# A change to a kernel

A Trainium2 kernel in Tile for eight cores. Each change is traced through the code before it is run; then its result is given, and at the end why.

## The inputs

From the reference program:

~~~python
kernel_name = 'mk_cond_seq_d1_seqx_r4_8a4a62'
~~~

The reference program's inputs, by name, type and shape, before any split over the cores:

~~~text
x: bfloat16 [16, 256, 256]
cond_1024: bfloat16 [16, 256]
L0_cond_adaln_mamba_w: bfloat16 [256, 768]
L0_cond_adaln_mamba_b: bfloat16 [768]
L0_cond_adaln_mlp_w: bfloat16 [256, 768]
L0_cond_adaln_mlp_b: bfloat16 [768]
L0_cond_mlp_w1: bfloat16 [256, 512]
L0_cond_mlp_w2: bfloat16 [256, 512]
L0_cond_mlp_w3: bfloat16 [512, 256]
L0_cond_fwd_in_w: bfloat16 [256, 1024]
L0_cond_fwd_xproj_w: bfloat16 [512, 640]
L0_cond_fwd_dt_bias: bfloat16 [512]
L0_cond_fwd_A_log: bfloat16 [512, 64]
L0_cond_fwd_D: bfloat16 [512]
L0_cond_fwd_out_w: bfloat16 [512, 256]
L0_cond_bwd_in_w: bfloat16 [256, 1024]
L0_cond_bwd_xproj_w: bfloat16 [512, 640]
L0_cond_bwd_dt_bias: bfloat16 [512]
L0_cond_bwd_A_log: bfloat16 [512, 64]
L0_cond_bwd_D: bfloat16 [512]
L0_cond_bwd_out_w: bfloat16 [512, 256]
~~~

## The kernel

This version passes the check below.

~~~python
from concourse import mybir
BF = mybir.dt.bfloat16
F32 = mybir.dt.float32
ALU = mybir.AluOpType
ACTF = mybir.ActivationFunctionType
ENG = mybir.EngineType
EPS = 1e-5
PRE = "L0_cond_"
DIRS = ("fwd", "bwd")
T = 512
L = 256
TC = 8
def input_shard_spec():
    ax = ("core_a", "core_b", "hbm")
    return {"x": (ax, None, None), "cond_1024": (ax, None)}
def kernel(tc, ins, outs):
    nc = tc.nc
    W = {k[len(PRE):]: v[:] for k, v in ins.items() if k.startswith(PRE)}
    x, cond, out = ins["x"][:], ins["cond_1024"][:], outs[0][:]
    with tc.sbuf_pool(name="const", bufs=1) as cp:
        IJ = cp.tile([128, 3, 128], BF, name="IJ")
        M32 = cp.tile([128, 32], BF, name="M32")
        M64 = cp.tile([128, 64], BF, name="M64")
        ones = cp.tile([1, 128], BF, name="ones")
        nc.gpsimd.memset(IJ[:], 0.0)
        def diag(ap, n, base, step):
            nc.gpsimd.affine_select(out=ap, in_=ap, pattern=[[step, n]], compare_op=ALU.not_equal, fill=1.0, base=base, channel_multiplier=1)
        diag(IJ[:, 0, :], 128, 0, -1)
        diag(IJ[:, 1, 0:64], 64, -63, 1)
        diag(IJ[:, 1, 64:128], 64, -127, 1)
        diag(IJ[:, 2, 64:128], 64, 0, -1)
        diag(IJ[:, 2, 0:64], 64, -64, -1)
        nc.gpsimd.memset(M32[:], 0.0)
        for l in range(4):
            diag(M32[:], 32, -32 * l, -1)
        nc.gpsimd.memset(M64[:], 0.0)
        for l in range(2):
            diag(M64[:], 64, -64 * l, -1)
        nc.gpsimd.memset(ones[:], 1.0)
        mhalf = cp.tile([128, 4], F32, name="mhalf")
        nc.gpsimd.memset(mhalf[:], -0.5)
        xt = cp.tile([128, 4, 256], BF, name="xt")
        ow, dD = {}, {}
        xs, sz, dtX, Ut, Ax, dcb, yg, ysb, CT, bc = {}, {}, {}, {}, {}, {}, {}, {}, {}, {}
        for d in DIRS:
            xs[d] = cp.tile([128, 4, T], BF, name=f"xs_{d}")
            sz[d] = cp.tile([128, 4, T], BF, name=f"sz_{d}")
            dtX[d] = cp.tile([128, 8, L], BF, name=f"dtX_{d}")
            Ut[d] = cp.tile([128, 4, 512], BF, name=f"Ut_{d}")
            Ax[d] = cp.tile([128, 2, 8, 64], BF, name=f"Ax_{d}")
            dcb[d] = cp.tile([128, 4, 64], BF, name=f"dcb_{d}")
            CT[d] = cp.tile([128, L], BF, name=f"CT_{d}")
            bc[d] = cp.tile([128, 4, 128], BF, name=f"bc_{d}")
            ysb[d] = cp.tile([128, 4, 512], BF, name=f"ysb_{d}")
            dD[d] = cp.tile([128, 4, 128], BF, name=f"dD_{d}")
            ow[d] = cp.tile([128, 4, 256], BF, name=f"ow_{d}")
        g1 = cp.tile([128, 256], F32, name="g1")
        g2 = cp.tile([128, 256], F32, name="g2")
        m2 = cp.tile([128, 4, 2], F32, name="m2")
        def layernorm(pool, src, name):
            st = pool.tile([128, 4, 6], F32, name=f"st_{name}")
            mv = pool.tile([128, 4, 2], F32, name=f"mv_{name}")
            rs = pool.tile([128, 4], F32, name=f"rs_{name}")
            xn = pool.tile([128, 4, 256], BF, name=f"xn_{name}")
            for k in range(4):
                nc.vector.bn_stats(out=st[:, k, :], in_=src[:, k, :])
                nc.vector.bn_aggr(out=mv[:, k, :], in_=st[:, k, :])
            nc.vector.tensor_scalar(out=rs[:], in0=mv[:, :, 1], scalar1=EPS, scalar2=None, op0=ALU.add)
            nc.gpsimd.tensor_tensor(out=rs[:], in0=rs[:], in1=mhalf[:], op=ALU.pow)
            for k in range(4):
                nc.vector.tensor_scalar(out=xn[:, k, :], in0=src[:, k, :], scalar1=mv[:, k, 0:1], scalar2=rs[:, k:k + 1], op0=ALU.subtract, op1=ALU.mult)
            return xn
        CH = [1, 2, 2, 2, 4, 4, 4, 4] + [TC] * 29
        CT0 = [1 + sum(CH[:c]) for c in range(len(CH))]
        CHUNK = [0] + [c for c, n in enumerate(CH) for _ in range(n)]
        GN = [min(8, 16 // n) for n in CH]
        NB = [32 // g for g in GN]
        END = [sum(NB[:c + 1]) for c in range(len(CH))]
        ORDER = [(c, f, g0, r) for c, n in enumerate(CH) for f in range(2) for g0 in range(0, 8, GN[c]) for r in range(2)]
        Bx, E, A, Y, H, TMP, Cx = {}, {}, {}, {}, {}, {}, {}
        with (
            tc.sbuf_pool(name="early", bufs=1) as ep,
            tc.psum_pool(name="psA", bufs=2) as psA,
            tc.manual_schedule(engines={ENG.PE, ENG.DVE, ENG.Activation, ENG.Pool}),
        ):
            emitted = 0
            def make_B(d, tb, h, lo, hi, eng):
                if lo == 0:
                    Bx[d, tb, h] = ep.tile([128, 32, 64], BF, name=f"Bx_{d}", bufs=2)
                n = hi - lo
                eng.tensor_tensor(out=Bx[d, tb, h][:, lo:hi], in0=bc[d][:, tb, 0:64].unsqueeze(1).to_broadcast([128, n, 64]), in1=M64[:, 32 * h + lo:32 * h + hi].unsqueeze(2).to_broadcast([128, n, 64]), op=ALU.mult)
            def put_C(d, tb, h):
                view = Cx[d, h][:].rearrange("p (t s) -> p t s", s=65)[:, :, 32 * h]
                t0 = tb * 64 + h * 32
                nc.gpsimd.tensor_copy(out=view, in_=CT[d][:, t0:t0 + 32])
            def make_E(d, c, eng):
                e = E[d, c] = ep.tile([128, 8, TC, 32], BF, name=f"E_{d}", bufs=2)
                n, t0 = CH[c], CT0[c]
                eng.tensor_tensor(out=e[:, :, 0:n], in0=dtX[d][:, :, t0:t0 + n].unsqueeze(3).to_broadcast([128, 8, n, 32]), in1=M32[:].unsqueeze(1).unsqueeze(1).to_broadcast([128, 8, n, 32]), op=ALU.mult)
            def bank():
                nonlocal emitted
                if emitted >= len(ORDER):
                    return
                c, f, g0, r = ORDER[emitted]
                emitted += 1
                d, n = DIRS[f], CH[c]
                G = GN[c]
                if g0 == 0 and r == 0:
                    A[d, c] = ep.tile([128, TC, 512], BF, name=f"A_{d}", bufs=3)
                ag = psA.tile([128, 512], F32, name="arg")
                R = slice(r * 64, r * 64 + 64)
                for g in range(G):
                    for b in range(2):
                        nc.tensor.matmul(ag[b * 64:b * 64 + 64, g * 32 * n:(g + 1) * 32 * n], lhsT=Ax[d][R, b, g0 + g, :], rhs=E[d, c][R, g0 + g, 0:n].rearrange("p t e -> p (t e)"), start=True, stop=True)
                o = A[d, c][:, 0:n].rearrange("p t (g r e) -> p g t r e", g=8, r=2)[:, g0:g0 + G, :, r, :]
                nc.scalar.activation(out=o, in_=ag[:, 0:G * n * 32].rearrange("p (g t e) -> p g t e", g=G, t=n), func=ACTF.Exp, scale=-1.0)
                if g0 + G == 8 and r == 1 and c + 2 < len(CH):
                    make_E(d, c + 2, nc.gpsimd)
            adw, inx, inz, xpw, alog, dtb, Dk, adT, adr, hT, dtbf = {}, {}, {}, {}, {}, {}, {}, {}, {}, {}, {}
            for s in ("mamba", "mlp"):
                adw[s] = ep.tile([128, 2, 768], BF, name=f"adw_{s}")
                adT[s] = ep.tile([128, 4], BF, name=f"adT_{s}")
                adr[s] = ep.tile([1, 256], BF, name=f"adr_{s}")
            for d in DIRS:
                inz[d] = ep.tile([128, 2, 512], BF, name=f"inz_{d}")
                xpw[d] = ep.tile([128, 4, 640], BF, name=f"xpw_{d}")
                hT[d] = ep.tile([128, 2, 4, 2, 64], BF, name=f"hT_{d}")
                Dk[d] = ep.tile([128, 4], BF, name=f"Dk_{d}")
            cT = ep.tile([128, 2, 2], BF, name="cT")
            cB = ep.tile([128, 2, 2, 64], BF, name="cB")
            S = ep.tile([128, 2, 2, 128], BF, name="S")
            u, dt = sz, ysb
            def modvec(ps, s, m):
                for c in range(4):
                    o = ps[:, 2 * c:2 * c + 2]
                    for k in range(2):
                        nc.tensor.matmul(o, lhsT=adw[s][:, k, c * 128:(c + 1) * 128], rhs=cT[:, k, :], start=(k == 0), stop=(k == 1))
                pv = ps[:, 0:8].rearrange("p (c b) -> p c b", c=4)
                nc.vector.tensor_tensor(out=m[:], in0=pv, in1=adT[s][:].unsqueeze(2).to_broadcast([128, 4, 2]), op=ALU.add)
                nc.vector.tensor_scalar(out=m[:, 2:4, :], in0=m[:, 2:4, :], scalar1=1.0, scalar2=None, op0=ALU.add)
            def gate(s, g):
                ps = psA.tile([128, 512], F32, name="arg")
                for k in range(2):
                    nc.tensor.matmul(ps[:, :256], lhsT=cB[:, k].rearrange("p b i -> p (b i)"), rhs=adw[s][:, k, 512:768], start=(k == 0), stop=False)
                nc.tensor.matmul(ps[:, :256], lhsT=ones[:], rhs=adr[s][:], start=False, stop=True)
                nc.scalar.activation(out=g[:], in_=ps[:, :256], func=ACTF.Copy)
            def zproj(d, m):
                ps = psA.tile([128, 512], F32, name="arg")
                for k in range(2):
                    nc.tensor.matmul(ps[:], lhsT=inz[d][:, k, m * 128:(m + 1) * 128], rhs=hT[d][:, k].rearrange("p a b t -> p (a b t)"), start=(k == 0), stop=(k == 1))
                nc.scalar.activation(out=sz[d][:, m, :], in_=ps[:], func=ACTF.Copy)
            def permute_rest(d, dg):
                ps = psA.tile([128, 512], F32, name="arg")
                tok = dt[d][:, dg, :].rearrange("p (k b i) -> p k b i", k=4, b=2)
                for jj in range(2):
                    for b in range(2):
                        nc.tensor.matmul(ps[:, jj * 192:(jj + 1) * 192], lhsT=S[:, jj, b, :], rhs=tok[:, 1:4, 1 - b, :], start=(b == 0), stop=(b == 1))
                nc.scalar.activation(out=dtX[d][:, 2 * dg:2 * dg + 2, 64:256], in_=ps[:, 0:384].rearrange("p (g t) -> p g t", g=2), func=ACTF.Copy)
            def c_state(ps, d, lo, hi):
                n = (hi - lo) * 64
                for b in range(2):
                    for k in range(4):
                        nc.tensor.matmul(ps[b * 64:(b + 1) * 64, 0:n], lhsT=xpw[d][:, k, 576:640], rhs=xs[d][:, k, :].rearrange("p (k b i) -> p k b i", k=4, b=2)[:, lo:hi, 1 - b, :], start=(k == 0), stop=(k == 3))
                return CT[d][:, lo * 64:hi * 64], ps[:, 0:n]
            def c_rest(d):
                o, i_ = c_state(psA.tile([128, 512], F32, name="arg"), d, 1, 4)
                nc.scalar.activation(out=o, in_=i_, func=ACTF.Copy)
            def u_tok(ps, d, tb):
                for m in range(4):
                    nc.tensor.matmul(ps[:, m * 128:(m + 1) * 128], lhsT=u[d][:, m, tb * 128:(tb + 1) * 128], rhs=IJ[:, 0, :], start=True, stop=True)
            def u_rest(d, tb):
                ps = psA.tile([128, 512], F32, name="arg")
                u_tok(ps, d, tb)
                nc.scalar.activation(out=Ut[d][:, tb, :], in_=ps[:], func=ACTF.Copy)
            with (
                tc.sbuf_pool(name="pre", bufs=1) as pp,
                tc.psum_pool(name="psP", bufs=6) as ps0,
            ):
                def misc():
                    return ps0.tile([128, 512], F32, name="misc")
                def load(eng, dst, src):
                    eng.dma_start(out=dst, in_=src)
                def kp(w):
                    return w.rearrange("(k p) n -> p k n", p=128)
                c2 = pp.tile([2, 256], BF, name="c2")
                for d in DIRS:
                    inx[d] = pp.tile([128, 2, 512], BF, name=f"inx_{d}")
                    alog[d] = pp.tile([128, 4, 64], BF, name=f"alog_{d}")
                    dtb[d] = pp.tile([128, 4], BF, name=f"dtb_{d}")
                load(nc.scalar, c2[:], cond)
                load(nc.sync, xt[0:64], x[1].rearrange("(k p) d -> p k d", p=64))
                load(nc.scalar, xt[64:128], x[0].rearrange("(k p) d -> p k d", p=64))
                load(nc.sync, adw["mamba"][:], kp(W["adaln_mamba_w"]))
                load(nc.scalar, adT["mamba"][:], W["adaln_mamba_b"][0:512].rearrange("(k p) -> p k", p=128))
                for d in DIRS:
                    load(nc.sync, alog[d][:], kp(W[f"{d}_A_log"]))
                for d in DIRS:
                    load(nc.sync, inx[d][:], kp(W[f"{d}_in_w"][:, 0:512]))
                for d in DIRS:
                    load(nc.scalar, dtb[d][:], W[f"{d}_dt_bias"].rearrange("(k p) -> p k", p=128))
                for d in DIRS:
                    load(nc.sync, xpw[d][:], kp(W[f"{d}_xproj_w"]))
                for d in DIRS:
                    load(nc.sync, inz[d][:], kp(W[f"{d}_in_w"][:, 512:1024]))
                load(nc.sync, adw["mlp"][:], kp(W["adaln_mlp_w"]))
                for s in ("mamba", "mlp"):
                    load(nc.sync, adr[s][:], W[f"adaln_{s}_b"][512:768].unsqueeze(0))
                load(nc.sync, adT["mlp"][:], W["adaln_mlp_b"][0:512].rearrange("(k p) -> p k", p=128))
                for d in DIRS:
                    load(nc.sync, Dk[d][:], W[f"{d}_D"].rearrange("(k p) -> p k", p=128))
                for d in DIRS:
                    load(nc.sync, ow[d][:], kp(W[f"{d}_out_w"]))
                wz = ysb["fwd"][:, 0, :]
                nc.vector.memset(wz, 0.0)
                def warm(n, cols=512):
                    ps = misc()
                    for _ in range(n):
                        nc.tensor.matmul(ps[:, 0:cols], lhsT=wz[:, 0:128], rhs=wz[:, 0:cols], start=True, stop=True)
                warm(8)
                st = pp.tile([128, 4, 6], F32, name="st")
                mv = pp.tile([128, 4, 2], F32, name="mv")
                rs = pp.tile([128, 4], F32, name="rs")
                xn = pp.tile([128, 4, 256], BF, name="xn")
                nc.gpsimd.memset(S[:], 0.0)
                for jj in range(2):
                    for b in range(2):
                        nc.gpsimd.tensor_copy(out=S[:, jj, b, :].rearrange("p (r c e) -> p r c e", r=2, c=2)[:, :, b, :], in_=IJ[:, 0, jj * 64:jj * 64 + 64].rearrange("p (r e) -> p r e", r=2))
                ps = misc()
                for k in range(2):
                    nc.tensor.matmul(ps[:, 2 * k:2 * k + 2], lhsT=c2[:, k * 128:(k + 1) * 128], rhs=IJ[0:2, 2, 64:66], start=True, stop=True)
                for bp in range(2):
                    nc.vector.tensor_copy(out=cT[:, :, bp], in_=ps[:, 0:4].rearrange("p (k b) -> p k b", k=2)[:, :, 1 - bp])
                for k in range(4):
                    nc.vector.bn_stats(out=st[:, k, :], in_=xt[:, k, :])
                    nc.vector.bn_aggr(out=mv[:, k, :], in_=st[:, k, :])
                nc.vector.tensor_scalar(out=rs[:], in0=mv[:, :, 1], scalar1=EPS, scalar2=None, op0=ALU.add)
                nc.gpsimd.tensor_tensor(out=rs[:], in0=rs[:], in1=mhalf[:], op=ALU.pow)
                m1 = pp.tile([128, 4, 2], F32, name="m1")
                modvec(misc(), "mamba", m1)
                for k in range(4):
                    nc.vector.tensor_scalar(out=xn[:, k, :], in0=xt[:, k, :], scalar1=mv[:, k, 0:1], scalar2=rs[:, k:k + 1], op0=ALU.subtract, op1=ALU.mult)
                Ae = {d: pp.tile([128, 4, 64], BF, name=f"Ae_{d}") for d in DIRS}
                for d in DIRS:
                    nc.scalar.activation(out=Ae[d][:], in_=alog[d][:], func=ACTF.Exp)
                nc.scalar.preload_act_table(ACTF.Silu)
                warm(6)
                def spread_A(d):
                    for b in range(2):
                        ps = misc()
                        for jj in range(2):
                            nc.tensor.matmul(ps[:, jj * 256:(jj + 1) * 256], lhsT=S[:, jj, b, :], rhs=Ae[d][:].rearrange("p g s -> p (g s)"), start=True, stop=True)
                        nc.scalar.activation(out=Ax[d][:, b].rearrange("p (g j) s -> p j g s", j=2), in_=ps[:].rearrange("p (j g s) -> p j g s", j=2, g=4), func=ACTF.Copy)
                for f, d in enumerate(DIRS):
                    for dm in range(2):
                        ps = misc()
                        for tb in range(4):
                            o = (tb, 3 - tb)[f]
                            nc.tensor.matmul(ps[:, o * 128:(o + 1) * 128], lhsT=xn[:, tb, dm * 128:(dm + 1) * 128], rhs=IJ[:, f, :], start=True, stop=True)
                        for bp in range(2):
                            o = hT[d][:, dm, :, bp, :]
                            i_ = ps[:].rearrange("p (k b i) -> p k b i", k=4, b=2)[:, :, bp, :]
                            if bp == 0:
                                nc.vector.tensor_scalar(out=o, in0=i_, scalar1=m1[:, 2 + dm, bp:bp + 1], scalar2=m1[:, dm, bp:bp + 1], op0=ALU.mult, op1=ALU.add)
                            else:
                                nc.scalar.activation(out=o, in_=i_, func=ACTF.Identity, scale=m1[:, 2 + dm, bp:bp + 1], bias=m1[:, dm, bp:bp + 1])
                warm(3)
                for d in DIRS:
                    for m in range(4):
                        ps = misc()
                        for k in range(2):
                            nc.tensor.matmul(ps[:], lhsT=inx[d][:, k, m * 128:(m + 1) * 128], rhs=hT[d][:, k].rearrange("p a b t -> p (a b t)"), start=(k == 0), stop=(k == 1))
                        nc.scalar.activation(out=xs[d][:, m, :], in_=ps[:], func=ACTF.Silu)
                for d in DIRS:
                    dtbf[d] = pp.tile([128, 4], F32, name=f"dtbf_{d}")
                    nc.vector.tensor_copy(out=dtbf[d][:], in_=dtb[d][:])
                for d in DIRS:
                    for h in range(2):
                        Cx[d, h] = ep.tile([128, 32 * 65], BF, name=f"Cx_{d}{h}")
                        nc.gpsimd.memset(Cx[d, h][:], 0.0)
                def xproj(d, o, m, lo, hi):
                    for k in range(4):
                        nc.tensor.matmul(o, lhsT=xpw[d][:, k, m * 128:(m + 1) * 128], rhs=xs[d][:, k, lo:hi], start=(k == 0), stop=(k == 3))
                def soft(d, m, lo, hi, i_):
                    nc.scalar.activation(out=dt[d][:, m, lo:hi], in_=i_, func=ACTF.Softplus, bias=dtbf[d][:, m:m + 1])
                def bc_tok(d, lo, hi):
                    ps = misc()
                    for tb in range(lo, hi):
                        for k in range(4):
                            nc.tensor.matmul(ps[:, tb * 128:(tb + 1) * 128], lhsT=xs[d][:, k, tb * 128:(tb + 1) * 128], rhs=xpw[d][:, k, 512:640], start=(k == 0), stop=(k == 3))
                    nc.vector.tensor_copy(out=bc[d][:, lo:hi].rearrange("p a b -> p (a b)"), in_=ps[:, lo * 128:hi * 128])
                def permute0(d):
                    ps = misc()
                    for g in range(8):
                        tok = dt[d][:, g // 2, 0:128].rearrange("p (b i) -> p b i", b=2)
                        for b in range(2):
                            nc.tensor.matmul(ps[:, g * 64:(g + 1) * 64], lhsT=S[:, g % 2, b, :], rhs=tok[:, 1 - b, :], start=(b == 0), stop=(b == 1))
                    nc.vector.tensor_copy(out=dtX[d][:, :, 0:64], in_=ps[:].rearrange("p (g t) -> p g t", g=8))
                for d in DIRS:
                    ps = misc()
                    for m in range(4):
                        xproj(d, ps[:, m * 128:(m + 1) * 128], m, 0, 128)
                    for m in range(4):
                        soft(d, m, 0, 128, ps[:, m * 128:(m + 1) * 128])
                    nc.vector.tensor_tensor(out=u[d][:, :, 0:128], in0=dt[d][:, :, 0:128], in1=xs[d][:, :, 0:128], op=ALU.mult)
                for d in DIRS:
                    for m in range(4):
                        ps = misc()
                        xproj(d, ps[:, 0:384], m, 128, 512)
                        soft(d, m, 128, 512, ps[:, 0:384])
                    permute0(d)
                    make_E(d, 0, nc.vector)
                    bc_tok(d, 0, 1)
                    make_B(d, 0, 0, 0, 8, nc.vector)
                    ps = misc()
                    u_tok(ps, d, 0)
                    nc.vector.tensor_copy(out=Ut[d][:, 0, :], in_=ps[:])
                    spread_A(d)
                for d in DIRS:
                    make_E(d, 1, nc.vector)
                for _ in range(END[0]):
                    bank()
                for d in DIRS:
                    o, i_ = c_state(misc(), d, 0, 1)
                    nc.vector.tensor_copy(out=o, in_=i_)
                    put_C(d, 0, 0)
                for _ in range(NB[1]):
                    bank()
                for d in DIRS:
                    make_B(d, 0, 0, 8, 32, nc.gpsimd)
                for d in DIRS:
                    bc_tok(d, 1, 4)
                    prod = pp.tile([128, 4, 64], F32, name="prod")
                    cb = pp.tile([128, 4], F32, name="cb")
                    nc.vector.tensor_tensor(out=prod[:], in0=bc[d][:, :, 0:64], in1=bc[d][:, :, 64:128], op=ALU.mult)
                    nc.vector.tensor_reduce(out=cb[:], in_=prod[:], axis=mybir.AxisListType.X, op=ALU.add)
                    nc.vector.tensor_tensor(out=dcb[d][:], in0=M64[:].unsqueeze(1).to_broadcast([128, 4, 64]), in1=cb[:].unsqueeze(2).to_broadcast([128, 4, 64]), op=ALU.mult)
                for d in DIRS:
                    nc.vector.tensor_tensor(out=u[d][:, :, 128:512], in0=dt[d][:, :, 128:512], in1=xs[d][:, :, 128:512], op=ALU.mult)
            with (
                tc.sbuf_pool(name="scan", bufs=1, reuse_waits="tile") as sp,
                tc.psum_pool(name="psS", bufs=2, reuse_waits="tile") as ps1,
            ):
                def outer(d, t):
                    H[d, t] = ps1.tile([128, 512], F32, name=f"H_{d}")
                    tb, tt = divmod(t, 64)
                    h, i = divmod(tt, 32)
                    for b in range(2):
                        q = slice((1 - b) * 64, (1 - b) * 64 + 64)
                        nc.tensor.matmul(H[d, t][b * 64:b * 64 + 64, :], lhsT=Bx[d, tb, h][q, i, :], rhs=Ut[d][q, tb, :], start=True, stop=(t == 0))
                def cbterm(tb):
                    for f, d in enumerate(DIRS):
                        Y[d, tb] = ps1.tile([128, 512], F32, name=f"Y_{d}", bufs=1)
                        for b in range(2):
                            q = slice((1 - b) * 64, (1 - b) * 64 + 64)
                            p = b ^ f
                            nc.tensor.matmul(Y[d, tb][p * 64:p * 64 + 64, :], lhsT=dcb[d][q, tb, :], rhs=Ut[d][q, tb, :], start=True, stop=False)
                def cterm(t, b):
                    tb, tt = divmod(t, 64)
                    h, i = divmod(tt, 32)
                    q = slice(b * 64, b * 64 + 64)
                    for f, d in enumerate(DIRS):
                        p = b ^ f
                        nc.tensor.matmul(Y[d, tb][p * 64:p * 64 + 64, :], lhsT=Cx[d, h][q, i * 64:(i + 1) * 64], rhs=TMP[d, t][q, :], start=False, stop=(tt == 63))
                    if b == 1:
                        return
                    if tt == 63:
                        for d in DIRS:
                            nc.scalar.activation(out=ysb[d][:, tb, :], in_=Y[d, tb][:], func=ACTF.Copy)
                    if tt % 32 == 31 and tb + 1 < 4:
                        for d in DIRS:
                            make_B(d, tb + 1, h, 0, 32, nc.gpsimd)
                            put_C(d, tb + 1, h)
                LEAD = 4
                for t in (1, 0):
                    for d in DIRS:
                        outer(d, t)
                pend = [(t, b) for t in range(1, L) for b in (1, 0)]
                hold = 10
                def drain(t):
                    nonlocal hold
                    if hold > 0:
                        hold -= 1
                        if hold == 4:
                            cbterm(pend[0][0] // 64)
                        return
                    for _ in range(2 if pend and pend[0][0] < t - 1 else 1):
                        if not pend or pend[0][0] >= t:
                            return
                        ct, b = pend.pop(0)
                        cterm(ct, b)
                        if ct % 64 == 63 and b == 0:
                            hold = 8
                            return
                def late_pool():
                    for d in DIRS:
                        put_C(d, 0, 1)
                        make_B(d, 0, 1, 0, 32, nc.gpsimd)
                def late_misc():
                    nc.gpsimd.tensor_copy(out=cB[:], in_=cT[:].unsqueeze(3).to_broadcast([128, 2, 2, 64]))
                    for d in DIRS:
                        nc.gpsimd.tensor_tensor(out=dD[d][:], in0=IJ[:, 0:1, :].to_broadcast([128, 4, 128]), in1=Dk[d][:].unsqueeze(2).to_broadcast([128, 4, 128]), op=ALU.mult)
                def modvec2():
                    modvec(psA.tile([128, 512], F32, name="arg"), "mlp", m2)
                jobs = [(12 + 2 * (4 * f + m), permute_rest, (d, m)) for f, d in enumerate(DIRS) for m in range(4)]
                jobs += [(28, c_rest, (d,)) for d in DIRS]
                jobs += [(32 + 6 * tb, u_rest, (d, tb)) for tb in range(1, 4) for d in DIRS]
                jobs += [(66 + 4 * (4 * f + m), zproj, (d, m)) for f, d in enumerate(DIRS) for m in range(4)]
                jobs += [(120, modvec2, ()), (132, gate, ("mamba", g1)), (136, gate, ("mlp", g2))]
                silu_done = False
                last = 0
                for t in range(1, L):
                    if t == 14:
                        late_pool()
                    if t == 100:
                        late_misc()
                    for f, d in enumerate(DIRS):
                        tmp = TMP[d, t] = sp.tile([128, 512], BF, name=f"tmp_{d}", bufs=8)
                        c = CHUNK[t]
                        i = t - CT0[c]
                        nc.vector.tensor_tensor(out=tmp[:], in0=H[d, t - 1][:], in1=A[d, c][:, i, :], op=ALU.mult)
                        if t + 1 < L:
                            if t + 2 < L:
                                outer(d, t + 1)
                            for b in range(2):
                                q = slice(b * 64, b * 64 + 64)
                                nc.tensor.matmul(H[d, t][q, :], lhsT=IJ[q, 0, b * 64:b * 64 + 64], rhs=tmp[q, :], start=False, stop=True)
                        if jobs and jobs[0][0] <= t and 2 * t + f >= last + 3 and hold == 0:
                            last = 2 * t + f
                            _, fn, args = jobs.pop(0)
                            fn(*args)
                            continue
                        drain(t)
                        goal = END[c] + (NB[c + 1] * (2 * i + f + 1) // (2 * CH[c]) if c + 1 < len(CH) else 0)
                        pair = emitted < len(ORDER) and ORDER[emitted][3] == f
                        for _ in range(2 if emitted < goal + LEAD else pair):
                            if emitted < len(ORDER) and ORDER[emitted][0] <= CHUNK[t - 1] + 2:
                                bank()
                        if emitted == len(ORDER) and not silu_done:
                            silu_done = True
                            for e in DIRS:
                                nc.scalar.activation(out=sz[e][:], in_=sz[e][:], func=ACTF.Silu)
                while pend:
                    drain(L + 1)
        with (
            tc.sbuf_pool(name="tail", bufs=1, reuse_waits="tile") as tp,
            tc.psum_pool(name="psT", bufs=6, reuse_waits="tile") as ps2,
        ):
            def tmisc():
                return ps2.tile([128, 512], F32, name="tmisc")
            w1 = tp.tile([128, 2, 512], BF, name="w1")
            w2 = tp.tile([128, 2, 512], BF, name="w2")
            w3 = tp.tile([128, 4, 256], BF, name="w3")
            nc.sync.dma_start(out=w1[:], in_=W["mlp_w1"].rearrange("(k p) n -> p k n", p=128))
            nc.sync.dma_start(out=w2[:], in_=W["mlp_w2"].rearrange("(k p) n -> p k n", p=128))
            nc.sync.dma_start(out=w3[:], in_=W["mlp_w3"].rearrange("(k p) n -> p k n", p=128))
            for f, d in enumerate(DIRS):
                yg[d] = tp.tile([128, 4, T], BF, name=f"yg_{d}")
                for tb in range(4):
                    ps = tmisc()
                    for dg in range(4):
                        o = ps[:, dg * 128:(dg + 1) * 128]
                        nc.tensor.matmul(o, lhsT=ysb[d][:, tb, dg * 128:(dg + 1) * 128], rhs=IJ[:, (2, 0)[f], :], start=True, stop=False)
                        nc.tensor.matmul(o, lhsT=dD[d][:, dg, :], rhs=xs[d][:, dg, tb * 128:(tb + 1) * 128], start=False, stop=True)
                    s = slice(tb * 128, (tb + 1) * 128)
                    nc.vector.tensor_tensor(out=yg[d][:, :, s], in0=ps[:].rearrange("p (g t) -> p g t", g=4), in1=sz[d][:, :, s], op=ALU.mult)
            ob = tp.tile([128, 4, 256], BF, name="ob")
            for k in range(4):
                ps = tmisc()
                for dg in range(4):
                    nc.tensor.matmul(ps[:, :256], lhsT=yg["bwd"][:, dg, k * 128:(k + 1) * 128], rhs=ow["bwd"][:, dg, :], start=(dg == 0), stop=(dg == 3))
                nc.vector.tensor_copy(out=ob[:, k, :], in_=ps[:, :256])
            x1 = tp.tile([128, 4, 256], F32, name="x1")
            for k in range(4):
                ps = tmisc()
                nc.tensor.matmul(ps[:, :256], lhsT=IJ[:, 1, :], rhs=ob[:, 3 - k, :], start=True, stop=False)
                for dg in range(4):
                    nc.tensor.matmul(ps[:, :256], lhsT=yg["fwd"][:, dg, k * 128:(k + 1) * 128], rhs=ow["fwd"][:, dg, :], start=False, stop=(dg == 3))
                nc.vector.tensor_tensor(out=x1[:, k, :], in0=ps[:, :256], in1=g1[:], op=ALU.mult)
                nc.vector.tensor_tensor(out=x1[:, k, :], in0=x1[:, k, :], in1=xt[:, k, :], op=ALU.add)
            xn2 = layernorm(tp, x1, "ln2")
            h2T = tp.tile([128, 2, 4, 128], BF, name="h2T")
            for dm in range(2):
                ps = tmisc()
                for tb in range(4):
                    nc.tensor.matmul(ps[:, tb * 128:(tb + 1) * 128], lhsT=xn2[:, tb, dm * 128:(dm + 1) * 128], rhs=IJ[:, 0, :], start=True, stop=True)
                for bp in range(2):
                    s = slice(bp * 64, bp * 64 + 64)
                    nc.vector.tensor_scalar(out=h2T[:, dm, :, s], in0=ps[:].rearrange("p (k t) -> p k t", k=4)[:, :, s], scalar1=m2[:, 2 + dm, bp:bp + 1], scalar2=m2[:, dm, bp:bp + 1], op0=ALU.mult, op1=ALU.add)
            gT = tp.tile([128, 4, T], BF, name="gT")
            for m in range(4):
                p1 = tmisc()
                for k in range(2):
                    nc.tensor.matmul(p1[:], lhsT=w1[:, k, m * 128:(m + 1) * 128], rhs=h2T[:, k].rearrange("p a b -> p (a b)"), start=(k == 0), stop=(k == 1))
                sg1 = tp.tile([128, T], BF, name="sg1", bufs=2)
                nc.scalar.activation(out=sg1[:], in_=p1[:], func=ACTF.Silu)
                p2 = tmisc()
                for k in range(2):
                    nc.tensor.matmul(p2[:], lhsT=w2[:, k, m * 128:(m + 1) * 128], rhs=h2T[:, k].rearrange("p a b -> p (a b)"), start=(k == 0), stop=(k == 1))
                nc.vector.tensor_tensor(out=gT[:, m, :], in0=p2[:], in1=sg1[:], op=ALU.mult)
            fin = tp.tile([128, 4, 256], BF, name="fin")
            for k in range(4):
                ps = tmisc()
                for m in range(4):
                    nc.tensor.matmul(ps[:, :256], lhsT=gT[:, m, k * 128:(k + 1) * 128], rhs=w3[:, m, :], start=(m == 0), stop=(m == 3))
                ft = tp.tile([128, 256], F32, name="ft", bufs=2)
                nc.vector.tensor_tensor(out=ft[:], in0=ps[:, :256], in1=g2[:], op=ALU.mult)
                nc.vector.tensor_tensor(out=fin[:, k, :], in0=ft[:], in1=x1[:, k, :], op=ALU.add)
            every = tp.tile([128, 8, 1024], BF, name="every")
            with tc.collective(replica_groups=[list(range(8))], shared_outs=[every[:]], sems=1) as cc:
                (recv,) = cc.sems
                cc.remote_dma_broadcast_einops(every[:], fin[:].rearrange("p k d -> p (k d)"), remote_sem=recv, repeat="R p f -> S p R f")
                cc.wait_inc(recv, 16, acquire=[every[:]])
            for r in range(8):
                for bp in range(2):
                    eng = (nc.sync, nc.scalar)[(r + bp) % 2]
                    eng.dma_start(out=out[2 * r + 1 - bp].rearrange("(k p) d -> p k d", p=64), in_=every[bp * 64:bp * 64 + 64, r, :].rearrange("p (k d) -> p k d", k=4))
~~~

## The check

Each version is built for the chip and then run in the instruction-level simulator with its race detector on. The run must end, and the outputs must be finite and agree with the reference within bounds. A version can fail by a data race, a semaphore race, a deadlock, NaN or inf, wrong values, a read of memory that it has not written, or a refusal by the build. The simulator fills memory that was never written with NaN and refuses most reads of bytes that still belong to an earlier tile. Tile gives a tile its slot at its first write; tiles of one tag take their slots in the order in which the code first writes them, while other ready work may be reordered; a deadlock over slots is found when the kernel is built. The race detector takes semaphore waits and drains, with what follows from them, as order. Queue order serves between TensorE's matmuls and transposes, except in the row-tile case below; on another engine it does not order a compute instruction's write after an earlier compute instruction's read, whatever the distance. It also counts as data races, when nothing orders them, two engines on one PSUM bank and 32-partition quadrant, reads included; two matmuls from different row tiles of one tiling mode into one bank and quadrant; and two Pool instructions in which different Q7 cores both read or both write the same 16 partitions, the cores being counted from each operand's start partition. A wait on an engine's compute instruction covers its earlier compute instructions. Most reads of SBUF or PSUM bytes last written under another tensor's name are refused, padding included.

## Change 1, to the kernel above

~~~diff
--- before.py
+++ after.py
@@ -243,13 +243,15 @@
                 for d in DIRS:
                     nc.scalar.activation(out=Ae[d][:], in_=alog[d][:], func=ACTF.Exp)
                 nc.scalar.preload_act_table(ACTF.Silu)
-                warm(6)
                 def spread_A(d):
                     for b in range(2):
                         ps = misc()
                         for jj in range(2):
                             nc.tensor.matmul(ps[:, jj * 256:(jj + 1) * 256], lhsT=S[:, jj, b, :], rhs=Ae[d][:].rearrange("p g s -> p (g s)"), start=True, stop=True)
                         nc.scalar.activation(out=Ax[d][:, b].rearrange("p (g j) s -> p j g s", j=2), in_=ps[:].rearrange("p (j g s) -> p j g s", j=2, g=4), func=ACTF.Copy)
+                for d in DIRS:
+                    spread_A(d)
+                warm(4)
                 for f, d in enumerate(DIRS):
                     for dm in range(2):
                         ps = misc()
@@ -314,26 +316,26 @@
                     ps = misc()
                     u_tok(ps, d, 0)
                     nc.vector.tensor_copy(out=Ut[d][:, 0, :], in_=ps[:])
-                    spread_A(d)
                 for d in DIRS:
                     make_E(d, 1, nc.vector)
+                for d in DIRS:
+                    o, i_ = c_state(misc(), d, 0, 1)
+                    nc.vector.tensor_copy(out=o, in_=i_)
+                for d in DIRS:
+                    bc_tok(d, 1, 4)
+                    prod = pp.tile([128, 4, 64], F32, name=f"prod_{d}")
+                    cb = pp.tile([128, 4], F32, name=f"cb_{d}")
+                    nc.vector.tensor_tensor(out=prod[:], in0=bc[d][:, :, 0:64], in1=bc[d][:, :, 64:128], op=ALU.mult)
+                    nc.vector.tensor_reduce(out=cb[:], in_=prod[:], axis=mybir.AxisListType.X, op=ALU.add)
+                    nc.vector.tensor_tensor(out=dcb[d][:], in0=M64[:].unsqueeze(1).to_broadcast([128, 4, 64]), in1=cb[:].unsqueeze(2).to_broadcast([128, 4, 64]), op=ALU.mult)
                 for _ in range(END[0]):
                     bank()
                 for d in DIRS:
-                    o, i_ = c_state(misc(), d, 0, 1)
-                    nc.vector.tensor_copy(out=o, in_=i_)
                     put_C(d, 0, 0)
                 for _ in range(NB[1]):
                     bank()
                 for d in DIRS:
                     make_B(d, 0, 0, 8, 32, nc.gpsimd)
-                for d in DIRS:
-                    bc_tok(d, 1, 4)
-                    prod = pp.tile([128, 4, 64], F32, name="prod")
-                    cb = pp.tile([128, 4], F32, name="cb")
-                    nc.vector.tensor_tensor(out=prod[:], in0=bc[d][:, :, 0:64], in1=bc[d][:, :, 64:128], op=ALU.mult)
-                    nc.vector.tensor_reduce(out=cb[:], in_=prod[:], axis=mybir.AxisListType.X, op=ALU.add)
-                    nc.vector.tensor_tensor(out=dcb[d][:], in0=M64[:].unsqueeze(1).to_broadcast([128, 4, 64]), in1=cb[:].unsqueeze(2).to_broadcast([128, 4, 64]), op=ALU.mult)
                 for d in DIRS:
                     nc.vector.tensor_tensor(out=u[d][:, :, 128:512], in0=dt[d][:, :, 128:512], in1=xs[d][:, :, 128:512], op=ALU.mult)
             with (
@@ -376,21 +378,42 @@
                         outer(d, t)
                 pend = [(t, b) for t in range(1, L) for b in (1, 0)]
                 hold = 10
-                def drain(t):
+                def can_c(t):
+                    return hold == 0 and pend and pend[0][0] < t
+                def next_c():
                     nonlocal hold
+                    ct, b = pend.pop(0)
+                    cterm(ct, b)
+                    if ct % 64 == 63 and b == 0:
+                        hold = 8
+                def can_a(t):
+                    return emitted < len(ORDER) and ORDER[emitted][0] <= CHUNK[t - 1] + 2
+                def unit(t, f, goal):
+                    nonlocal hold
+                    n = 2 * t + f
                     if hold > 0:
                         hold -= 1
                         if hold == 4:
                             cbterm(pend[0][0] // 64)
-                        return
-                    for _ in range(2 if pend and pend[0][0] < t - 1 else 1):
-                        if not pend or pend[0][0] >= t:
-                            return
-                        ct, b = pend.pop(0)
-                        cterm(ct, b)
-                        if ct % 64 == 63 and b == 0:
-                            hold = 8
-                            return
+                    late = goal + LEAD - emitted
+                    if not can_c(t):
+                        nC, nA = 0, 2 if late > -8 else 0
+                    else:
+                        lag = n - 2 * pend[0][0] - 3 + pend[0][1]
+                        match = can_a(t) and ORDER[emitted][3] == f
+                        nC, nA = 1, 1 if match else 0
+                        if lag >= 2 and (late <= -2 or n % 4 == 0):
+                            nC, nA = 2, (0 if late <= -2 else nA)
+                        elif not match and (late > 2 or n % 4 == 2 and late > 0):
+                            nA = 2
+                        elif late > 3 and n % 4 == 2:
+                            nA = 2
+                    for _ in range(nC):
+                        if can_c(t):
+                            next_c()
+                    for _ in range(nA):
+                        if can_a(t):
+                            bank()
                 def late_pool():
                     for d in DIRS:
                         put_C(d, 0, 1)
@@ -429,18 +452,14 @@
                             _, fn, args = jobs.pop(0)
                             fn(*args)
                             continue
-                        drain(t)
                         goal = END[c] + (NB[c + 1] * (2 * i + f + 1) // (2 * CH[c]) if c + 1 < len(CH) else 0)
-                        pair = emitted < len(ORDER) and ORDER[emitted][3] == f
-                        for _ in range(2 if emitted < goal + LEAD else pair):
-                            if emitted < len(ORDER) and ORDER[emitted][0] <= CHUNK[t - 1] + 2:
-                                bank()
+                        unit(t, f, goal)
                         if emitted == len(ORDER) and not silu_done:
                             silu_done = True
                             for e in DIRS:
                                 nc.scalar.activation(out=sz[e][:], in_=sz[e][:], func=ACTF.Silu)
                 while pend:
-                    drain(L + 1)
+                    next_c()
         with (
             tc.sbuf_pool(name="tail", bufs=1, reuse_waits="tile") as tp,
             tc.psum_pool(name="psT", bufs=6, reuse_waits="tile") as ps2,
~~~

### Trace

1. The hunks in order.
   - `warm(6)` goes. `spread_A` for both directions moves up, before the hT loop, and `warm(4)` follows (tag `misc`, six PSUM slots; `Ae`, `S`, `Ax`).
   - `c_state` and the `bc_tok(d, 1, 4)`/`dcb` block move ahead of the first banks. `prod` and `cb` get one name per direction in `pp`.
   - `drain` becomes `can_c`, `next_c`, `can_a` and `unit`. This alters when `cterm` (reads TMP, tag `tmp_{d}`, bufs=8) and `bank` (writes A, tag `A_{d}`, bufs=3) are emitted.
   - The t loop calls `unit(t, f, goal)`, and the tail loop calls `next_c()`.

2. Does `spread_A` run before its inputs exist? `S` is memset and copied on Pool earlier in the code, and the `Ae` activations stand just above. `Ax` is first read by `bank()`, still later. Each `ps` of tag `misc` is consumed by the activation right after its matmuls. Closed. Copy may share a table set with Silu, which affects time only.

3. Do the moved `c_state` and `bc_tok(d, 1, 4)` read finished data? Both need `xs` (all 512 columns written by the Silu loop) and `xpw`. `prod` reads all of `bc[d]`: block 0 from the earlier `bc_tok(d, 0, 1)` and blocks 1 to 3 from the line above. `put_C` still follows the `CT` copy, and `Cx` is memset earlier. The two extra small tiles cost about 1 KiB per partition in a pool that closes before `scan`. Closed.

4. Can `can_a` let A overrun its three slots? A bank of chunk c needs the readers of chunk c-3 already issued. `ORDER[emitted][0] <= CHUNK[t - 1] + 2` gives c-3 < CHUNK[t-1], so they are. Closed.

5. The remaining question is pace. TMP at t reuses the slot of t-8, whose last reader is `cterm(t-8, 0)`. PE and DVE are in `manual_schedule`, so their order is the code's order. At t, the H matmuls reading tmp(t) precede whatever `unit` emits. So `cterm(t-8, 0)` must have been emitted before step t. Does the new rule ensure that?

6. Constants: NB = 4,4,4,4,8,8,8,8,16,...; END = 4,8,12,16,24,32,40,48,64,...; emitted is 8 on entry. r is emitted % 2. With n = 2t+f, `hold` falls from 10 at n=2 to 0 at n=11.
   - n=2,3: two banks each, 12.
   - n=4,5: blocked by `can_a`.
   - n=6,7: 16.
   - n=8,9: blocked.
   - n=10: 18.
   - n=11: hold is 0, pend[0]=(1,1), lag=7, late=2, r=0 against f=1. One cterm, no bank.

7. First trips after the hold. `nC` becomes 2 only for lag >= 2 with late <= -2 or n % 4 == 0.
   - n=12: late 4, two cterms, one bank (19).
   - n=13: 20. n=14: 22. n=15: 24.
   - n=16: two cterms, 25. n=17: 26. n=18: 28. n=19: 30.
   - n=20: two cterms, 31. n=21: 32. n=22: 33. n=23: 34.
   
   cterms so far: 1+2+3+2+3+2+3 = 16, so pend[0]=(9,1). Late stays from 2 to 6.

8. Now jobs. `permute_rest` thresholds are t = 12,14,...,26, so with `last + 3` met they fire at n = 24,28,...,52. Each n is a multiple of 4, and `continue` skips `unit`. Exactly the catch-up units are taken. Does late <= -2 catch up instead?
   - n=25: goal 34, late 4, r=0 not matching f=1, two banks (36).
   - n=26: late 3, 37. n=27: late 3, 38.
   - The pattern holds: 42 after n=31, 46 after n=35, 50 after n=39.
   - n=41: goal 52, late 6, 52. n=42: 54. n=43: 56.
   - n=45: goal 60, late 8, 58. n=46: 60. n=47: 62.
   
   Late never goes negative, so each group of four units emits three cterms while two time steps need four.

9. Count onward. From n=25 to n=55 there are 24 non-job units with one cterm each, since behind on banks late stays positive: 16+24 = 40, so pend[0]=(21,1). At n=56 (t=28) `c_rest` has threshold 28 and last=52, so it takes the unit too. At n=57 one cterm is emitted, leaving pend[0]=(21,0).
   At t=29, tag `tmp_fwd` is written for the 29th time and takes the slot of tmp 21. `cterm(21, 0)`, which reads `TMP[d, t][q, :]`, has not been emitted.
   On DVE, the `tensor_tensor` of t=29 waits for that release. On PE, `cterm(21, 0)` stands behind the identity matmuls reading tmp 29. Each waits for the other.

10. Could the removed rule have prevented this? The old `drain` took two cterms whenever `pend[0][0] < t - 1`, on every unit, so a job's loss was regained. The new code keeps no such bound near eight steps. The lag test alone, without late or n % 4, gives nothing.

11. Bank pace, briefly. At t=24 chunk 8 begins and END[8]=64, but emitted is 62. n=48 is a job, so at n=49 the bwd `tensor_tensor` reads `A["bwd", 8]` while ORDER entries 62 and 63 (g0=6, r=0 and 1) are unwritten. Those bytes are still an earlier chunk's. That is a second fault, and it would appear only in a run.

12. Weighing. Steps 2 to 4 close. Two faults stand on the printed arithmetic: the slot cycle on `tmp` at t=29 and the read of incomplete A at t=24. The second comes earlier in the program, but the slot cycle is met when the kernel is built, before any simulated read. A deadlock is therefore forecast, with the unwritten read as the alternative.

Verdict before the run: it deadlocks (chance of passing: 4 in 100).

### Result

The version deadlocked.

~~~text
concourse.bass_interp.DeadlockException: Deadlock detected!
Tile E_bwd_2084 (needed by I-2085, InstTensorTensor from kernel.py::99) is waiting for a slot of tag 'E_bwd' (without tag= or offset=, a tile's tag is its name) of pool 'early' (bufs=2); all of that tag's slots are held by E_bwd_1621, E_bwd_1843.
Tile tmp_fwd_2005 (needed by I-2006, InstTensorTensor from kernel.py::443) is waiting for a slot of tag 'tmp_fwd' (without tag= or offset=, a tile's tag is its name) of pool 'scan' (bufs=8); all of that tag's slots are held by tmp_fwd_1688, tmp_fwd_1732, tmp_fwd_1767, tmp_fwd_1809, tmp_fwd_1845, tmp_fwd_1888, tmp_fwd_1922, tmp_fwd_1967.
Tile H_fwd_2007 (needed by I-2008, InstMatmult from kernel.py::351) is waiting for a slot of tag 'H_fwd' (without tag= or offset=, a tile's tag is its name) of pool 'psS' (bufs=2); all of that tag's slots are held by H_fwd_1924, H_fwd_1969.
If the tiles on a line above must be live at the same time, raise bufs= for their tag or give some of them another tag.
Core 0, ins I-2009, InstMatmult from kernel.py::351 deadlocked waiting for instruction I-2008, InstMatmult from kernel.py::351 to start in instruction I-2009
Core 0, ins I-2010, InstMatmult from kernel.py::449 deadlocked waiting for instruction I-2006, InstTensorTensor from kernel.py::443 to complete in instruction I-2010
Core 0, ins I-2010, InstMatmult from kernel.py::449 deadlocked waiting for instruction I-2009, InstMatmult from kernel.py::351 to start in instruction I-2010
Core 0, ins I-2011, InstMatmult from kernel.py::449 deadlocked waiting for instruction I-2006, InstTensorTensor from kernel.py::443 to complete in instruction I-2011
Core 0, ins I-2011, InstMatmult from kernel.py::449 deadlocked waiting for instruction I-2010, InstMatmult from kernel.py::449 to start in instruction I-2011
Core 0, ins I-2012, InstMatmult from kernel.py::365 deadlocked waiting for instruction I-2011, InstMatmult from kernel.py::449 to start in instruction I-2012
[cut]
~~~

## Trying a fix

Step 9 found this cycle: `tmp_fwd_2005`, needed by I-2006 at line 443, finds all eight slots held, and I-2010 and I-2011 on TensorE wait for I-2006. The repair bounds the cterm lag unconditionally, and issues the banks missing at t=24 that step 11 found.

~~~diff
--- before.py
+++ after.py
@@ -402,5 +402,5 @@
                         lag = n - 2 * pend[0][0] - 3 + pend[0][1]
                         match = can_a(t) and ORDER[emitted][3] == f
-                        nC, nA = 1, 1 if match else 0
+                        nC, nA = 2 if lag >= 4 else 1, 1 if match else 0
                         if lag >= 2 and (late <= -2 or n % 4 == 0):
                             nC, nA = 2, (0 if late <= -2 else nA)
@@ -433,4 +433,6 @@
                 last = 0
                 for t in range(1, L):
+                    while emitted < END[CHUNK[t]]:
+                        bank()
                     if t == 14:
                         late_pool()
~~~

The `tmp` slots need lag at most 12 at even n. With two cterms from lag 4, jobs at least three units apart keep it at 4, and a hold adds at most 7, giving 11. The new loop adds two banks at t=24, whose A slots have only readers already issued. Bank choice is otherwise unchanged. What remains is a hidden race or space fault in the moved preamble, which the trace closed. A pass is likely. Chance of passing: 86 in 100.

The patched version passed the check.

With both hunks the version passes, so the slot cycle that the message reports is gone and no missing bank is met; nothing was run on a chip. "Unconditionally" is too strong: `unit` emits no cterm while `hold` is positive, and a job skips it. The patch adds no waits by name. It gives up the pace of one cterm per unit at lag 4 or more, where it now emits two, and even bank spacing where the new loop runs. Neither hunk was tested alone. The job condition is another place to bound the lag.

## Why change 1 failed

A slot returns only after its tile's last reader, and under `manual_schedule` the code's order is each listed engine's order. Both come from the code and the message. So lag may be at most 12 when an even n begins. Before the change, a unit without a hold took up to two cterms whenever `pend[0][0] < t - 1`, and so regained a job's loss.

The second fault has its own rule: all banks of a chunk in one direction must be emitted before the first multiply that reads that direction's A tile. In a unit that no job took, the removed lines tried two banks whenever `emitted < goal + LEAD`, within the same bound on the chunk that `can_a` keeps.

On a chip. The build stops while the instructions are being ordered, so no program exists and nothing reaches a chip.

The trace in hindsight. The forecast was right, by the right cause; steps 8 and 9 decided it.

Step 10, "on every unit", is false: the old `drain` returned without a cterm while `hold > 0`. Step 9, "behind on banks", is false at n=26: emitted is 36 against goal 35, and `late` is positive through LEAD=4.

Step 11's second fault stands in the code, 62 emitted against END[8]=64, but no run showed it. The patched version removes it with `while emitted < END[CHUNK[t]]`.

To carry over. When a change paces readers of a rotating tag by hand, count the emitted readers through a stretch where other jobs skip the pacing step, and check that the lag stays inside `bufs`. A catch-up tied to `n % 4 == 0` can coincide with the jobs that take exactly those turns.
